# A change to a kernel

A Trainium2 kernel in raw Bass. Each change is traced through the code before it is run; then its result is given, and at the end why.

## The inputs

From the reference program:

~~~python
kernel_name = 'mk_lm_tower_d1_tok_ids768_r4_5d4cfe'
~~~

The reference program's inputs, by name, type and shape:

~~~text
x: int32 [16, 128]
mask_BS_i1_0: int32 [16, 128]
pos_BS: int32 [16, 128]
L0_tok_word_emb: float32 [30522, 192]
L0_tok_pos_emb: float32 [128, 192]
L0_tok_type_emb: float32 [2, 192]
L0_tok_gamma: float32 [192]
L0_tok_beta: float32 [192]
L0_attn_in_proj_weight: float32 [576, 192]
L0_attn_in_proj_bias: float32 [576]
L0_attn_logit_scale: float32 [12, 1, 1]
L0_attn_head_scale: float32 [12, 1, 1]
L0_attn_out_w: float32 [192, 192]
L0_attn_out_b: float32 [192]
L0_ffn_Wqk: float32 [192, 384]
L0_ffn_bqk: float32 [384]
L0_ffn_Wv: float32 [3, 192, 64]
L0_ffn_bv: float32 [3, 64]
L0_ffn_conv_w: float32 [64, 1, 3]
L0_ffn_conv_b: float32 [64]
L0_ffn_glob: float32 [4, 64]
L0_ffn_pos_bias: float32 [64, 64]
L0_ffn_Wg1: float32 [192, 32]
L0_ffn_bg1: float32 [32]
L0_ffn_Wg2: float32 [32, 3]
L0_ffn_bg2: float32 [3]
L0_ffn_Wp: float32 [192, 192]
L0_ffn_bp: float32 [192]
~~~

## The kernel

This version passes the check below. Parts that the changes do not touch are left out, as marked.

~~~python
from contextlib import ExitStack
import concourse.bass as bass
from concourse import mybir
ALU = mybir.AluOpType
ACT = mybir.ActivationFunctionType
AX = mybir.AxisListType
F32 = mybir.dt.float32
F32R = mybir.dt.float32r
F16 = mybir.dt.float16
BF16 = mybir.dt.bfloat16
I32 = mybir.dt.int32
U32 = mybir.dt.uint32
P = 128
# ... lines 14 to 17 left out
def block_kernel(nc, word_ids, type_ids, pos_ids, word_emb, pos_emb, type_emb, gamma, beta,
                 w_in, b_in, logit_scale, head_scale, w_out, b_out,
                 w_qk, b_qk, w_v, b_v, conv_w, conv_b, w_g1, b_g1, w_g2, b_g2, w_p, b_p,
                 h_scratch, out):
    C = word_emb.shape[1]
    T = word_ids.shape[1]
    H = logit_scale.shape[0]
    D = C // H
    L = out.shape[0]
    NPOS = P // L
    E = b_g2.shape[0]
    HD = C // E
    G1 = b_g1.shape[0]
    CB = C - P
    NG = 3
    J = H // 2
    U = L // 2
# ... lines 35 to 41 stand in the diff
            return ctx.enter_context(nc.sbuf_tensor(name, shape, dt))
        def pb(name, shape, dt=F32):
            return ctx.enter_context(nc.psum_tensor(name, shape, dt))
        def sem(name):
            return ctx.enter_context(nc.semaphore(name))
        def two(name, shape, dt=F32):
            return [sb(f"{name}{i}", shape, dt) for i in range(2)]
        ids_w = sb("ids_w", [P, T], I32)
        ids_t = sb("ids_t", [P, T], I32)
        type_f = sb("type_f", [P, T])
        pos_row_i = sb("pos_row_i", [P, T * P], I32)
        iota_p = sb("iota_p", [P, 1])
        pos_tab = sb("pos_tab", [P, C])
        type_tab = sb("type_tab", [P, 2, C])
# ... lines 56 to 60 left out
        beta_b = sb("beta_b", [P, C])
        ident = sb("ident", [P, P])
        ident_h = sb("ident_h", [P, P], F16)
        ident_b = sb("ident_b", [P, P], BF16)
        minus_half = sb("minus_half", [P, 2 * H])
        keep_in = sb("keep_in", [P, 4 * P], F16)
        eps = sb("eps", [P, 3])
        own_pos = sb("own_pos", [P, NPOS], F16)
        lscale = sb("lscale", [P, H])
        lscale_min = sb("lscale_min", [P, H])
        qk_scale = sb("qk_scale", [P, 2 * H])
        wi_f = sb("wi_f", [P, 2, NQKV])
        wi_hi = sb("wi_hi", [P, 2, NQKV], F32R)
        wi_lo = sb("wi_lo", [P, 2, NQKV], F32R)
# ... lines 75 to 83 stand in the diff
        mm_sel = sb("mm_sel", [P, J, P], F16)
        mm_lhs = sb("mm_lhs", [P, J, P], F16)
        causal = sb("causal", [P, 2, P], BF16)
        conv_c = sb("conv_c", [HD, 4])
        wg2_b = sb("wg2_b", [P, E, G1])
        bg2_b = sb("bg2_b", [P, E])
        word = sb("word", [P, T, C])
        h0 = sb("h0", [P, T, C])
        onehot = two("onehot", [P, P], BF16)
        emb_a = two("emb_a", [P, C])
        emb_b = two("emb_b", [P, C])
        st1 = two("st1", [P, 6])
        mv1 = two("mv1", [P, 2])
        ve1 = two("ve1", [P, 1])
# ... lines 98 to 101 left out
        ve2 = two("ve2", [P, 1])
        rs2 = two("rs2", [P, 1])
        xn = two("xn", [P, 2 * P])
        xt_hi = two("xt_hi", [P, 2, P], F32R)
        xt_lo = two("xt_lo", [P, 2, P], F32R)
        qkf = two("qkf", [P, 2 * C])
        sq = two("sq", [P, 2 * C])
        ssq = two("ssq", [P, 2 * H])
        ssc = two("ssc", [P, 2 * H])
        rno = two("rno", [P, 2 * H])
        rnk = two("rnk", [P, 2 * H])
        unit = two("unit", [P, 2 * C])
        qks = two("qks", [P, 2 * H, 4 * D], F16)
        qkt = two("qkt", [P, NG, 4, P], F16)
# ... lines 116 to 126 stand in the diff
        psC = pb("psC", [P, 512])
        psD = pb("psD", [P, 512])
        psS = pb("psS", [P, 2, 512])
        psT = pb("psT", [P, 2, 512])
        LAST = 6
        LO = LAST + 2
        s_ids = sem("ids_loaded")
        s_tabs = sem("tables_loaded")
        s_zero = sem("weights_zeroed")
        s_win = sem("w_in_loaded")
        s_w2 = sem("w2_loaded")
        s_wop = sem("w_out_loaded")
        s_misc = sem("misc_loaded")
        s_pc = sem("pool_constants")
# ... lines 141 to 146 left out
        s_one = sem("ones_columns")
# ... lines 148 to 151 left out
        s_ws = sem("w_out_scaled")
# ... lines 153 to 156 left out
        s_pos = sem("pos_rows_out")
# ... lines 158 to 166 left out
        s_lo = sem("x_lo_made")
        s_qk = sem("qk_done")
        s_qkv = sem("qkv_done")
        s_sq = sem("squares_done")
        s_ss = sem("square_sums")
        s_rn = sem("rnorm_done")
        s_unit = sem("unit_done")
        s_uh = sem("unit_hi")
        s_ul = sem("unit_lo")
        s_v = sem("v_copied")
        s_va = sem("v_augmented")
        s_tr = sem("qk_transposed")
        s_qkt = sem("qkt_copied")
        s_sc = sem("scores_done")
        s_mx = sem("max_done")
        s_mT = sem("max_transposed")
        s_nmt = sem("max_copied")
# ... lines 184 to 193 stand in the diff
        hb = word
        p_st = two("p_st", [P, 2, 6])
        p_mv = two("p_mv", [P, 2, 2])
        p_ve = two("p_ve", [P, 2])
        p_rs = two("p_rs", [P, 2])
        p_xn = two("p_xn", [P, 2, 2 * P])
        p_xh = two("p_xh", [P, 2, 2 * P], F32R)
        p_xl = two("p_xl", [P, 2, 2 * P], F32R)
        qk_all = sb("qk_all", [P, U, 4, 2 * P])
        q0_raw = [pos_row_i[0:HD, 2 * P * i:2 * P * (i + 1)].bitcast(F32) for i in range(2)]
        v_all = sb("v_all", [P, U * 2 * E, HD + 1])
        p_rl = two("p_rl", [P, 2, G1])
        p_rw = two("p_rw", [P, 2, E, G1])
        g_lg = sb("g_lg", [P, L * E])
# ... lines 208 to 225 left out
        p_ex = [x[:, 0:E].rearrange("p e a n -> p (e a) n") for x in et]
        p_pt = [x[:, E:2 * E].rearrange("p e a n -> p (e a) n") for x in et]
# ... lines 228 to 265 left out
        pX = [psA, psB]
        pQ = [psT, psS]
        pV = [psC, psD]
        pS = [psB[:, 0:2 * P], psS[:, 0, 0:2 * P], psS[:, 1, 0:2 * P]]
        pP = [psC, psD]
        pO = psT[:, 0, 0:2 * E * (HD + 1)].rearrange("p (i d) -> p i d", d=HD + 1)
        pR = psT[:, 1, 0:2 * C]
        pY = psA
        block = ctx.enter_context(nc.Block())
        def wait(eng, s, value):
            if not isinstance(value, int) or value > 0:
                eng.wait_ge(s, value)
        def steps(eng, stages, n, last, enter=None):
            lo = last + 2
            hi = lo + (n - lo) // 2 * 2
            def one(s):
                stages(s, s % 2, lambda off: 0 <= s - off < n)
            for s in range(lo):
                one(s)
            if enter:
                enter()
            with eng.Fori(lo, hi - 1, 2) as s:
                for k in range(2):
                    stages(s + k, (lo + k) % 2, lambda off: True)
            for s in range(hi, n + last):
# ... lines 291 to 298 stand in the diff
            sp.dma_start(pos_row_i[:], pos_ids.partition_broadcast(P)).then_inc(s_tabs, 16)
            sp.dma_start(type_tab[:].rearrange("p a c -> p (a c)"),
                         type_emb.rearrange("a c -> (a c)").partition_broadcast(P)).then_inc(s_tabs, 16)
            sp.dma_start(wi_f[:, 0, :], w_in[0:P, :]).then_inc(s_win, 16)
            sp.wait_ge(s_zero, 1)
# ... lines 304 to 315 stand in the diff
            for dst, src in ((slice(0, 2 * C), w_qk), (slice(3 * C, NW2), w_g1)):
                sp.dma_start(w2_f[:, 0, dst], src[0:P, :]).then_inc(s_w2, 16)
                sp.dma_start(w2_f[0:CB, 1, dst], src[P:C, :]).then_inc(s_w2, 16)
            for e in range(E):
                dst = slice(2 * C + e * HD, 2 * C + (e + 1) * HD)
                sp.dma_start(w2_f[:, 0, dst], w_v[e, 0:P, :]).then_inc(s_w2, 16)
                sp.dma_start(w2_f[0:CB, 1, dst], w_v[e, P:C, :]).then_inc(s_w2, 16)
            sp.dma_start(w2_f[CB:CB + 1, 1, 0:2 * C], b_qk.unsqueeze(0)).then_inc(s_w2, 16)
            sp.dma_start(w2_f[CB:CB + 1, 1, 2 * C:3 * C], b_v.rearrange("e d -> (e d)").unsqueeze(0)).then_inc(s_w2, 16)
            sp.dma_start(w2_f[CB:CB + 1, 1, 3 * C:NW2], b_g1.unsqueeze(0)).then_inc(s_w2, 16)
            sp.dma_start(conv_c[:, 0:3], conv_w.rearrange("c a k -> c (a k)")).then_inc(s_w2, 16)
            sp.dma_start(conv_c[:, 3:4], conv_b.unsqueeze(1)).then_inc(s_w2, 16)
            sp.dma_start(wg2_b[:].rearrange("p e g -> p (e g)"), w_g2.rearrange("e g -> (e g)").partition_broadcast(P)).then_inc(s_w2, 16)
            sp.dma_start(bg2_b[:], b_g2.partition_broadcast(P)).then_inc(s_w2, 16)
            def store_h1(t, b):
                wait(sp, s_h1, t + 1)
                sp.dma_start(h_scratch[bass.ts(t, P), :], h1t[b][:]).then_inc(s_st1[b], 16)
# ... lines 333 to 336 left out
            def load_rows(t0, t1, signal):
                for b in range(2):
                    sp.wait_ge(s_st1[b], 16 * ((t1 + 1 - b) // 2))
                rows = slice(NPOS * t0, NPOS * t1)
                sp.dma_start(hb[rows, :, :], src[rows, :, :]).then_inc(signal, 16)
            steps(sp, stages, T - 2, LAST)
            load_rows(0, T - 2, q_early)
            for t in range(T - 2, T):
                store_h1(t, t % 2)
            for t in range(T - 2, T):
                load_rows(t, t + 1, q_late)
            def store_out(u, b):
                wait(sp, q_o, u + 1)
                sp.dma_start(out[bass.ds(2 * u, 2), :, :].rearrange("a n c -> n a c"), p_o[b]).then_inc(s_out[b], 16)
# ... lines 351 to 353 left out
            steps(sp, stages2, U, 2)
            for b in range(2):
                sp.wait_ge(s_out[b], 16 * (U // 2))
        @block.gpsimd
        def _(pool):
            pool.iota(iota_p[:], pattern=[[0, 1]], base=0, channel_multiplier=1,
                      allow_small_or_imprecise_dtypes=True).then_inc(s_pc, 1)
            pool.memset(ident[:], 0.0).then_inc(s_pc, 1)
            pool.wait_ge(s_pc, 2)
            pool.affine_select(out=ident[:], in_=ident[:], compare_op=ALU.not_equal, fill=1.0, base=0,
# ... lines 364 to 402 left out
            def rnorm(t, b):
# ... lines 404 to 409 left out
                pool.tensor_tensor(rnk[b][:], rno[b][:], qk_scale[:], ALU.mult).then_inc(s_rn, 1)
            def unit_lo(t, b):
                wait(pool, s_uh, 2 * t + 2)
                u = unit[b][:].rearrange("p (h d) -> p h d", d=D)
                pool.tensor_tensor(qks[b][:, 0:H, D:2 * D], u[:, 0:H, :], qks[b][:, 0:H, 0:D], ALU.subtract).then_inc(s_ul, 1)
                pool.tensor_tensor(qks[b][:, H:2 * H, 2 * D:3 * D], u[:, H:2 * H, :], qks[b][:, H:2 * H, 0:D], ALU.subtract).then_inc(s_ul, 1)
# ... lines 416 to 438 left out
            steps(pool, stages, T, LAST)
            def gate(u, b):
                wait(pool, q_rl, u + 1)
                wait(pool, q_lg, u - 1)
                pool.tensor_tensor(p_rw[b][:], p_rl[b][:].unsqueeze(2).broadcast_to([P, 2, E, G1]),
                                   wg2_b[:].unsqueeze(1).broadcast_to([P, 2, E, G1]), ALU.mult).then_inc(q_gp, 1)
# ... lines 445 to 472 left out
        def _(act):
            act.dma_start(pos_tab[:], pos_emb).then_inc(s_tabs, 16)
            act.dma_start(ids_t[:], type_ids).then_inc(s_tabs, 16)
            act.dma_start(gamma_b[:], gamma.partition_broadcast(P)).then_inc(s_misc, 16)
            act.dma_start(beta_b[:], beta.partition_broadcast(P)).then_inc(s_misc, 16)
            act.dma_start(lscale[:], logit_scale.rearrange("h a b -> (h a b)").partition_broadcast(P)).then_inc(s_misc, 16)
            act.wait_ge(s_qsc, 1)
            act.activation(qk_scale[:, 0:H], lscale_min[:], ACT.Exp).then_inc(s_qsc, 1)
            act.wait_ge(s_win, 48)
            act.activation(wi_hi[:], wi_f[:], ACT.Copy).then_inc(s_wh, 1)
            def late_setup():
                act.wait_ge(s_w2, 16 * 17)
                act.activation(w2_hi[:], w2_f[:], ACT.Copy).then_inc(s_w2h, 1)
            def x_hi(t, b):
                wait(act, s_xT, t + 1)
                wait(act, s_qkv, t - 1)
                act.activation(xt_hi[b][:].rearrange("p a n -> p (a n)"), psA[:, 2 * P:4 * P], ACT.Copy).then_inc(s_hi, 1)
            def copy_qk(t, b):
# ... lines 491 to 500 stand in the diff
            def unit_hi(t, b, of_k):
                wait(act, s_unit, t + 1)
                wait(act, s_tr, 3 * (t - 1))
                u = unit[b][:].rearrange("p (h d) -> p h d", d=D)
                if isinstance(t, int) and t == 0:
                    act.wait_ge(s_qm, 4 * 4)
                if of_k:
                    to = qks[b][:, H:2 * H, 0:2 * D].rearrange("p h (a x) -> p h a x", x=D)
                else:
                    to = qks[b][:, 0:H, :].rearrange("p h (a x) -> p h a x", x=2 * D)[:, :, :, 0:D]
                act.activation(to, u[:, of_k * H:(of_k + 1) * H, :].unsqueeze(2).broadcast_to([P, H, 2, D]), ACT.Copy).then_inc(s_uh, 1)
            def copy_qkt(t, b, g):
                wait(act, s_tr, 3 * t + g + 1)
                wait(act, s_st, 3 * (t - 2) + g + 1)
                act.activation(qkt[b][:, g, :, :].rearrange("p a n -> p (a n)"), trb, ACT.Copy).then_inc(s_qkt, 1)
            def copy_max(t, b):
                wait(act, s_mT, t + 1)
                wait(act, s_st, 3 * (t - 1))
                act.activation(nmt[b][:], mtb, ACT.Copy).then_inc(s_nmt, 1)
            def exps(t, b, g):
                wait(act, s_st, 3 * t + g + 1)
                wait(act, s_pv, 3 * (t - 2) + g + 1)
# ... lines 523 to 532 stand in the diff
                        exps(s - 5, 1 - b, g)
                    if g == 0 and on(2):
                        squares(s - 2, b)
                    if g == 2 and on(1):
                        x_hi(s - 1, 1 - b)
                    if on(4):
                        copy_qkt(s - 4, b, g)
                    if g > 0 and on(3):
# ... lines 541 to 550 stand in the diff
            def p_hi(u, b):
                wait(act, q_xT, u + 1)
                wait(act, q_vg, u - 1)
                act.activation(p_xh[b][:].rearrange("p a n -> p (a n)"), pX[b][:], ACT.Copy).then_inc(q_hi, 1)
            def p_qkcopy(u, b):
                wait(act, q_qk, u + 1)
                to = qk_all[:, bass.ds(u, 1), :, :].rearrange("p o x n -> p (o x) n")
                f = float(HD) ** -0.5
                wait(act, q_cv, 2 * (u - 1))
                act.activation(q0_raw[b], pQ[b][0:HD, 0, 0:2 * P], ACT.Copy).then_inc(q_qe, 1)
                act.activation(to[0:HD, 0, :], pQ[b][0:HD, 0, 0:2 * P], ACT.Identity, bias=conv_c[:, 3:4], scale=conv_c[:, 1:2]).then_inc(q_qe, 1)
                act.activation(to[HD:P, 0, :], pQ[b][HD:P, 0, 0:2 * P], ACT.Copy).then_inc(q_qe, 1)
                act.activation(to[:, 1, :], pQ[b][:, 0, 2 * P:4 * P], ACT.Copy, scale=f).then_inc(q_qe, 1)
                act.activation(to[0:HD, 2, :], pQ[b][0:HD, 1, 0:2 * P], ACT.Copy).then_inc(q_qe, 1)
                act.activation(to[0:HD, 3, :], pQ[b][HD:P, 1, 0:2 * P], ACT.Copy, scale=f).then_inc(q_qe, 1)
            def p_vgcopy(u, b):
# ... lines 567 to 570 left out
                for a in range(2):
                    act.activation(v_all[:, bass.ds((2 * u + a) * E, E), 0:HD], vg[:, a, 0:C].rearrange("p (e d) -> p e d", e=E), ACT.Copy).then_inc(q_vc, 1)
# ... lines 573 to 591 left out
            def p_ptcopy(u, b):
                wait(act, q_pT, 2 * u + 1)
                wait(act, q_pv, u - 1)
                act.activation(p_pt[b][:, 0:3, :].rearrange("p a n -> p (a n)"), pP[0][:, 0:3 * P], ACT.Copy).then_inc(q_pa, 1)
            def p_ytcopy(u, b):
                wait(act, q_yT, u + 1)
                wait(act, q_pr, u - 1)
                act.activation(p_yt[b].rearrange("p a n -> p (a n)"), pY[:], ACT.Copy).then_inc(q_yt, 1)
# ... lines 600 to 602 left out
                if on(0):
                    p_exp(s, b, 0)
                if on(2):
                    p_ytcopy(s - 2, b)
                if on(0):
                    p_exp(s, b, 1)
                if on(1):
                    p_ptcopy(s - 1, 1 - b)
                if on(0):
                    p_exp(s, b, 2)
                if isinstance(s, int) and s == 0:
                    gate_exp_again()
            steps(act, stages3, U, 2)
        @block.vector
# ... lines 617 to 623 stand in the diff
            dve.memset(eps[:, 2:3], 1e-12)
            dve.memset(minus_half[:], -0.5).then_inc(s_zero, 1)
            dve.memset(keep_in[:], 1.0).then_inc(s_id, 1)
            dve.wait_ge(s_pc, 3)
            dve.tensor_copy(ident_h[:], ident[:]).then_inc(s_id, 1)
            dve.tensor_copy(ident_b[:], ident[:]).then_inc(s_id, 1)
            for b in range(2):
                dve.memset(qks[b][:].rearrange("p h x -> p (h x)").bitcast(U32), 0)
                dve.memset(nmx[b][:].bitcast(U32), 0)
            dve.memset(mm_own[:], MASK_K).then_inc(s_zero, 1)
# ... lines 634 to 647 stand in the diff
            def mask_columns():
                for b in range(2):
                    for h0_, f in ((0, MASK_Q), (H, MASK_K)):
                        dve.tensor_scalar(qks[b][:, h0_:h0_ + H, 3 * D:3 * D + NPOS],
                                          own_pos[:].unsqueeze(1).broadcast_to([P, H, NPOS]), f, None, ALU.mult).then_inc(s_qm, 1)
                    dve.memset(qks[b][:, 0:H, 3 * D + NPOS:3 * D + NPOS + 1], -MASK_Q).then_inc(s_qm, 1)
                    dve.memset(qks[b][:, H:2 * H, 3 * D + NPOS:3 * D + NPOS + 1], MASK_K).then_inc(s_qm, 1)
                    for p in range(2):
                        o = 64 * p + J
                        dve.tensor_scalar(nmx[b][:, o:o + NPOS], own_pos[:], MASK_Q, None, ALU.mult).then_inc(s_qm, 1)
                        dve.memset(nmx[b][:, o + NPOS:o + NPOS + 1], -MASK_Q).then_inc(s_qm, 1)
            mask_columns()
            dve.wait_ge(s_tabs, 64)
            dve.tensor_tensor(type_diff[:], type_tab[:, 1, :], type_tab[:, 0, :], ALU.subtract).then_inc(s_tb, 1)
# ... lines 662 to 666 left out
            dve.tensor_tensor(pos_rest[:, 0, :], pos_tab0[:], pos_parts[:, 0, :], ALU.subtract).then_inc(s_pp, 1)
            dve.wait_ge(s_pp, 2)
            dve.tensor_copy(pos_parts[:, 1, :], pos_rest[:, 0, :]).then_inc(s_pp, 1)
            dve.wait_ge(s_pp, 3)
            dve.tensor_tensor(pos_parts[:, 2, :], pos_rest[:, 0, :], pos_parts[:, 1, :], ALU.subtract).then_inc(s_pp, 1)
            def early_setup():
                dve.wait_ge(s_misc, 16 * 3)
                dve.tensor_scalar(lscale_min[:], lscale[:], LOG_SCALE_MAX, None, ALU.min).then_inc(s_qsc, 1)
                dve.memset(qk_scale[:, H:2 * H], KEY_SCALE).then_inc(s_qsc, 1)
                dve.wait_ge(s_wh, 1)
                dve.tensor_tensor(wi_lo[:], wi_f[:], wi_hi[:].bitcast(F32), ALU.subtract).then_inc(s_wl, 1)
            def mask_sums():
                dve.wait_ge(s_mm, 8)
                dve.tensor_tensor(mm_sum[:], mm_own[:, 0, :], mm_own[:, 1, :], ALU.add).then_inc(s_mm, 1)
# ... lines 681 to 688 stand in the diff
                dve.tensor_tensor(w2_lo[:], w2_f[:], w2_hi[:].bitcast(F32), ALU.subtract).then_inc(s_w2l, 1)
            def build_onehot(t, b):
                wait(dve, s_pos, t - 1)
                dve.tensor_scalar(onehot[b][:], pos_row_i[:, bass.ts(t, P)], iota_p[:, 0:1], None, ALU.is_equal).then_inc(s_oh, 1)
            def embed(t, b):
                if isinstance(t, int) and t < LO:
                    dve.wait_ge(s_word[t], 16)
                if not isinstance(t, int) or t >= 1:
                    wait(dve, s_nd, 2 * (t - 1) + 1)
                dve.scalar_tensor_tensor(emb_a[b][:], type_diff[:], type_f[:, bass.ds(t, 1)],
                                         word[:, bass.ds(t, 1), :].rearrange("p a c -> p (a c)"), ALU.mult, ALU.add).then_inc(s_e1, 1)
                if not isinstance(t, int) or t >= 1:
                    stats2_end(t - 1, 1 - b)
            def embed_rows(t, b):
                wait(dve, s_e1, 4 * t + 1)
                wait(dve, s_pos, t + 1)
                dve.tensor_tensor(emb_b[b][:], emb_a[b][:], psA[:, 0:C], ALU.add).then_inc(s_e1, 1)
# ... lines 706 to 711 left out
            def centre(t, b):
                wait(dve, s_e1, 4 * t + 4)
                dve.scalar_tensor_tensor(nrg[b][:], emb_b[b][:], mv1[b][:, 0:1], gamma_b[:], ALU.subtract, ALU.mult).then_inc(s_aff, 1)
            def normalise(t, b):
                wait(dve, s_ln1, 2 * t + 2)
                wait(dve, s_aff, 2 * t + 1)
                dve.scalar_tensor_tensor(h0[:, bass.ds(t, 1), :].rearrange("p a c -> p (a c)"), nrg[b][:], rs1[b][:, 0:1], beta_b[:],
                                         ALU.mult, ALU.add).then_inc(s_aff, 1)
# ... lines 720 to 730 left out
            def normalise2(t, b, more=None):
# ... lines 732 to 735 left out
                dve.tensor_scalar(xn[b][:, 0:C], h0[:, bass.ds(t, 1), :].rearrange("p a c -> p (a c)"), mv2[b][:, 0:1], rs2[b][:, 0:1],
                                  ALU.subtract, ALU.mult).then_inc(s_xn, 1)
            def x_lo(t, b):
                wait(dve, s_hi, t + 1)
                dve.tensor_tensor(xt_lo[b][:].rearrange("p a n -> p (a n)"), psA[:, 2 * P:4 * P],
                                  xt_hi[b][:].bitcast(F32).rearrange("p a n -> p (a n)"), ALU.subtract).then_inc(s_lo, 1)
            def square_sums(t, b):
                wait(dve, s_sq, t + 1)
                dve.tensor_reduce(ssq[b][:], sq[b][:].rearrange("p (h d) -> p h d", d=D), AX.X, ALU.add).then_inc(s_ss, 1)
                wait(dve, s_ss, 2 * t + 1)
                dve.tensor_scalar(ssc[b][:], ssq[b][:], 1e-24, None, ALU.max).then_inc(s_ss, 1)
            def units(t, b):
                wait(dve, s_rn, 2 * t + 2)
                wait(dve, s_ul, 2 * (t - 1))
                dve.tensor_tensor(unit[b][:].rearrange("p (h d) -> p h d", d=D), qkf[b][:].rearrange("p (h d) -> p h d", d=D),
                                  rnk[b][:].unsqueeze(2).broadcast_to([P, 2 * H, D]), ALU.mult).then_inc(s_unit, 1)
# ... lines 752 to 758 stand in the diff
                dst = nmx[b][:].rearrange("q (p x) -> q p x", p=2)[:, :, 2 * g:2 * g + 2]
                dve.tensor_reduce(dst, psS[:, :, 0:2 * P].rearrange("q p (j c) -> q p j c", j=2), AX.X, ALU.max,
# ... lines 761 to 771 stand in the diff
                    wait(dve, s_st1[b], (t - b) * 8)
                dve.tensor_tensor(h1t[b][:], psA[:, 0:C], h0[:, bass.ds(t, 1), :].rearrange("p a c -> p (a c)"), ALU.add).then_inc(s_h1, 1)
            dve.wait_ge(s_pc, 1)
            dve.wait_ge(s_misc, 16 * 3)
            def stages(s, b, on):
                if on(0):
                    if on(1):
                        stats2_waits(s - 1)
                    build_onehot(s, b)
                if on(1):
                    stats2(s - 1, 1 - b)
                if on(0):
                    embed(s, b)
# ... lines 785 to 817 left out
                if isinstance(s, int):
# ... lines 819 to 823 left out
                    if s == T + 1:
                        w2_setup()
            steps(dve, stages, T, LAST, lambda: dve.wait_ge(s_word[LO], 16 * (T - LO)))
# ... lines 827 to 834 left out
            def p_norm(u, b):
                wait(dve, q_rs, 2 * u + 2)
                wait(dve, q_xT, u - 1)
                for a in range(2):
                    dve.tensor_scalar(p_xn[b][:, a, 0:C], hb[:, bass.ds(2 * u + a, 1), :].rearrange("p a c -> p (a c)"), p_mv[b][:, a, 0:1],
                                      p_rs[b][:, a:a + 1], ALU.subtract, ALU.mult).then_inc(q_xn, 1)
# ... lines 841 to 844 left out
            def p_conv(u, b):
# ... lines 846 to 848 left out
                dve.scalar_tensor_tensor(c[:, :, 1:P], q0[:, :, 0:P - 1], conv_c[:, 0:1], c[:, :, 1:P], ALU.mult, ALU.add).then_inc(q_cv, 1)
                wait(dve, q_cv, 2 * u + 1)
                dve.scalar_tensor_tensor(c[:, :, 0:P - 1], q0[:, :, 1:P], conv_c[:, 2:3], c[:, :, 0:P - 1], ALU.mult, ALU.add).then_inc(q_cv, 1)
# ... lines 852 to 874 left out
            def bc(x):
                return x.unsqueeze(2).broadcast_to([P, L, E])
            def gate_softmax():
                dve.wait_ge(q_lg, U)
                dve.tensor_tensor(three(g_lb[:]), three(g_lg[:]), bg2_b[:].unsqueeze(1).broadcast_to([P, L, E]), ALU.add).then_inc(q_gd, 1)
# ... lines 880 to 883 left out
            def gate_probs():
# ... lines 885 to 887 left out
                dve.reciprocal(g_rs[:], g_sm[:]).then_inc(q_gd, 1)
                dve.wait_ge(q_gd, 5)
                dve.tensor_tensor(three(g_g[:]), three(g_ex[:]), bc(g_rs[:]), ALU.mult).then_inc(q_gd, 1)
            def gate_keep():
# ... lines 892 to 898 left out
                dve.tensor_tensor(g_ks[:].unsqueeze(2), g_kp[:, :, 0:1], g_kp[:, :, 2:3], ALU.add).then_inc(q_gd, 1)
                dve.wait_ge(q_gd, 10)
                dve.tensor_scalar(g_kp[:, :, 1:2], g_ks[:].unsqueeze(2), -1.0, 2.0, ALU.mult, ALU.add).then_inc(q_gd, 1)
            def gate_weights():
                dve.wait_ge(q_gd, 11)
                dve.wait_ge(q_ga, 2)
                dve.tensor_tensor(three(g_ek[:]), three(g_eg[:]), g_kp[:], ALU.mult).then_inc(q_gd, 1)
# ... lines 906 to 908 left out
                dve.reciprocal(g_er[:], g_es[:]).then_inc(q_gd, 1)
                dve.wait_ge(q_gd, 14)
                dve.tensor_tensor(three(g_w[:]), three(g_ek[:]), bc(g_er[:]), ALU.mult).then_inc(q_gd, 1)
# ... lines 912 to 919 left out
            def p_outs(u, b):
                wait(dve, q_pv, u + 1)
                dve.reciprocal(p_ri[b][:].unsqueeze(2), pO[:, :, HD:HD + 1]).then_inc(q_fc, 1)
# ... lines 923 to 925 left out
                dve.tensor_tensor(p_fc[b][:], p_ri[b][:], g_w[:, bass.ds(2 * E * u, 2 * E)], ALU.mult).then_inc(q_fc, 1)
                wait(dve, q_fc, 2 * u + 2)
                wait(dve, q_yT, u - 1)
                dve.tensor_tensor(p_y[b][:, :, 0:C].rearrange("p a (e d) -> p a e d", e=E),
                                  pO[:, :, 0:HD].rearrange("p (a e) d -> p a e d", a=2),
                                  p_fc[b][:].rearrange("p (a e) -> p a e", a=2).unsqueeze(3).broadcast_to([P, 2, E, HD]), ALU.mult).then_inc(q_y, 1)
# ... lines 932 to 954 left out
                    p_outs(s - 1, 1 - b)
            gate_softmax()
            steps(dve, stages3, U, 2)
        @block.tensor
        def _(pe):
            WARM_END = {4: 10, 5: 0}
            def keep_warm(bank, n, width=P):
                for _ in range(n):
                    pe.matmul(bank[:, 0:width], ident_h[:], keep_in[:, 0:width], start=True, stop=True)
            pe.wait_ge(s_pc, 3)
            pe.wait_ge(s_id, 3)
            keep_warm(psT[:, 0, :], 60)
            pe.wait_ge(s_pp, 4)
# ... lines 968 to 973 stand in the diff
            def x_transpose(t, b):
                wait(pe, s_xn, t + 1)
                wait(pe, s_e1, 4 * (t + 1) + 2 if not isinstance(t, int) else 4 * min(t + 1, T - 1) + 2)
                wait(pe, s_h1, t - 4)
                for c in range(2):
                    m = pe.transpose(psA[:, (c + 2) * P:(c + 3) * P], xn[b][:, c * P:(c + 1) * P], ident[:])
                m.then_inc(s_xT, 1)
            def qkv_parts(b):
                parts = [(xt_hi[b], wi_hi), (xt_hi[b], wi_lo), (xt_lo[b], wi_hi)]
                return [(x[:, c, :], w[:, c, :], k + c == 0, k == 2 and c == 1) for k, (x, w) in enumerate(parts) for c in range(2)]
            def qk_product(t, b):
                wait(pe, s_lo, t + 1)
                wait(pe, s_qc, t)
                if isinstance(t, int) and t == 0:
                    pe.wait_ge(s_wl, 1)
                    pe.wait_ge(s_one, 2)
                for x, w, first, last in qkv_parts(b):
                    m = pe.matmul(psC[:, 0:2 * C], x, w[:, 0:2 * C], start=first, stop=last)
# ... lines 992 to 1000 stand in the diff
                wait(pe, s_qkt, 3 * t + g)
                if g == 0:
                    wait(pe, s_nmt, t)
                for i in range(4):
                    h0_ = (i // 2) * H + 4 * g + 2 * (i % 2)
                    m = pe.transpose(trb[:, i * P:(i + 1) * P], qks[b][:, h0_:h0_ + 2, :].rearrange("p h x -> p (h x)"), ident_h[:])
                m.then_inc(s_tr, 1)
            def scores(t, b, g):
                wait(pe, s_qkt, 3 * t + g + 1)
                wait(pe, s_mx, 3 * t + g)
                for j in range(2):
                    for p in range(2):
                        r = slice(64 * p, 64 * p + 64)
# ... lines 1014 to 1017 left out
                pe.transpose(mtb, nmx[b][:], ident_h[:]).then_inc(s_mT, 1)
            def scores_t(t, b, g):
                wait(pe, s_nmt, t + 1)
                wait(pe, s_ex, 3 * t + g)
                if isinstance(t, int) and t + g == 0:
                    pe.wait_ge(s_mm, 10)
                for j in range(2):
                    for p in range(2):
                        r = slice(64 * p, 64 * p + 64)
                        rs = slice(64 * p, 64 * p + 3 * D)
                        o = psT[:, p, j * P:(j + 1) * P]
                        pe.matmul(o, mm_lhs[r, 2 * g + j, :], nmt[b][r, :], start=True, stop=False)
                        m = pe.matmul(o, qkt[b][rs, g, 2 + j, :], qkt[b][rs, g, j, :], start=False, stop=True)
                m.then_inc(s_st, 1)
# ... lines 1032 to 1057 stand in the diff
                    scores_t(s - 5, 1 - b, 0)
                if on(4):
                    transposes(s - 4, b, 0)
                if on(6):
                    project(s - 6, b)
                if on(5):
                    scores_t(s - 5, 1 - b, 1)
                    weighted(s - 5, 1 - b, 0)
                if on(4):
                    scores(s - 4, b, 0)
                    transposes(s - 4, b, 1)
                if on(0):
                    pos_rows(s, b)
# ... lines 1071 to 1083 left out
                    keep_warm(psT[:, 0, :], 14)
                if on(1):
                    qk_product(s - 1, 1 - b)
                elif isinstance(s, int) and s > T:
                    wait(pe, s_qc, T)
                    keep_warm(psC, 12)
                if on(4):
                    scores(s - 4, b, 2)
                if on(1):
                    v_product(s - 1, 1 - b)
                if on(4):
                    max_transpose(s - 4, b)
                if isinstance(s, int) and s in WARM_END:
                    wait(pe, s_qc, s)
# ... lines 1098 to 1105 stand in the diff
                wait(pe, q_xn, 2 * u + 2)
                if isinstance(u, int) and u == 0:
                    pe.wait_ge(s_h1, T)
                    pe.wait_ge(s_w2l, 1)
                    pe.wait_ge(s_cz, 1)
                wait(pe, q_lo, u - 1)
                for c in range(2):
                    for a in range(2):
                        o = 256 * c + P * a
                        m = pe.transpose(pX[b][:, o:o + P], p_xn[b][:, a, c * P:(c + 1) * P], ident[:])
                m.then_inc(q_xT, 1)
            def p_qkv(u, b):
                wait(pe, q_lo, u + 1)
                wait(pe, q_qe, 6 * (u - 1))
# ... lines 1120 to 1142 left out
            def p_scores(u, b, e):
# ... lines 1144 to 1147 left out
                for a in range(2):
                    col = slice(a * P, (a + 1) * P)
# ... lines 1150 to 1153 left out
            def p_pT(u, b):
                for i in range(2 * E):
# ... lines 1156 to 1160 left out
                    m = pe.transpose(pP[i // 3][:, (i % 3) * P:(i % 3 + 1) * P], p_ex[b][:, i, :], ident[:])
# ... lines 1162 to 1171 left out
            def p_yT(u, b):
                wait(pe, q_y, u + 1)
                wait(pe, q_yt, u)
                for c in range(2):
                    for a in range(2):
                        o = 256 * c + P * a
                        m = pe.transpose(pY[:, o:o + P], p_y[b][:, a, c * P:(c + 1) * P], ident[:])
# ... lines 1179 to 1186 left out
            def stages3(s, b, on):
# ... lines 1188 to 1190 left out
                if isinstance(s, int) and s < 2:
                    keep_warm(psA, 14)
# ... lines 1193 to 1198 left out
                if isinstance(s, int) and s == 0:
                    keep_warm(psA, 14)
                if isinstance(s, int) and s == 1:
                    keep_warm(psA, 14)
# ... lines 1203 to 1207 left out
            keep_warm(psA, 20)
# ... lines 1209 to 1212 left out
_INS = ['word_ids', 'type_ids', 'pos_ids', 'word_emb', 'pos_emb', 'type_emb', 'gamma', 'beta',
        'w_in', 'b_in', 'logit_scale', 'head_scale', 'w_out', 'b_out', 'w_qk', 'b_qk', 'w_v', 'b_v',
        'conv_w', 'conv_b', 'w_g1', 'b_g1', 'w_g2', 'b_g2', 'w_p', 'b_p']
def kernel(**inputs):
    import numpy as _np
    import concourse.bacc as _bacc
    from concourse import mybir as _mybir
    from concourse.bass_utils import run_bass_kernel_spmd as _run
    a = {k: _np.asarray(v) for k, v in inputs.items()}
    seqs, positions = a['x'].shape
    near = 128 // seqs
    def by_tile(ids):
        return ids.reshape(seqs, positions // near, near).transpose(1, 2, 0)
    laid = {
        'word_ids': by_tile(a['x']).reshape(-1, 128).T,
        'type_ids': by_tile(a['mask_BS_i1_0']).reshape(-1, 128).T,
        'pos_ids': by_tile(a['pos_BS']).reshape(-1),
# ... lines 1230 to 1236 stand in the diff
    order = _np.concatenate([_np.arange(hd) + hd * e for e in (0, 1, 3, 4, 2, 5)])
    laid['w_qk'] = a['L0_ffn_Wqk'][:, order]
    laid['b_qk'] = a['L0_ffn_bqk'][order]
    laid['w_g2'] = a['L0_ffn_Wg2'].T
    for name, key in (('w_v', 'Wv'), ('b_v', 'bv'), ('conv_w', 'conv_w'), ('conv_b', 'conv_b'), ('w_g1', 'Wg1'),
                      ('b_g1', 'bg1'), ('b_g2', 'bg2'), ('w_p', 'Wp'), ('b_p', 'bp')):
        laid[name] = a['L0_ffn_' + key]
    nc = _bacc.Bacc("TRN2", target_bir_lowering=False, num_devices=1)
    arrays, args = {}, []
    for name in _INS:
        x = _np.ascontiguousarray(laid[name])
        arrays[f"in_{name}"] = x
        args.append(nc.dram_tensor(f"in_{name}", x.shape, _mybir.dt.from_np(x.dtype), kind="ExternalInput").ap())
# ... lines 1250 to 1255 left out
~~~

## The check

Each version is built for the chip and then run in the instruction-level simulator with its race detector on. The run must end, and the outputs must be finite and agree with the reference within bounds. A version can fail by a data race, a semaphore race, a deadlock, NaN or inf, wrong values, a read of memory that it has not written, or a refusal by the build. The simulator fills memory that was never written with NaN and refuses most reads of bytes that still belong to an earlier tile.

## Change 1, to the kernel above

~~~diff
--- before.py
+++ after.py
@@ -35,7 +35,8 @@
     NQKV = 3 * C
     NW2 = 3 * C + G1
     DA = D + 1
-    WIDE = 3
+    SLOT = 32
+    HG = H // NG
     ctx = ExitStack()
     with ctx:
         def sb(name, shape, dt=F32):
@@ -75,9 +76,9 @@
         w2_f = sb("w2_f", [P, 2, NW2])
         w2_hi = sb("w2_hi", [P, 2, NW2], F32R)
         w2_lo = sb("w2_lo", [P, 2, NW2], F32R)
-        wo_f = sb("wo_f", [P, 2, C])
-        wo_s = sb("wo_s", [P, 2, C])
-        hs_col = sb("hs_col", [P, 2])
+        wo_f = sb("wo_f", [P, NG, C])
+        wo_s = sb("wo_s", [P, NG, C])
+        hs_col = sb("hs_col", [P, NG])
         wp_f = sb("wp_f", [P, 2, C])
         mm_own = sb("mm_own", [P, 2, P], F16)
         mm_sum = sb("mm_sum", [P, P], F16)
@@ -116,11 +117,12 @@
         nmx = two("nmx", [P, P], F16)
         nmt = two("nmt", [P, P], F16)
         vnew = two("vnew", [P, C])
-        vaug = two("vaug", [P, H + WIDE - 1, DA])
+        vaug = two("vaug", [P, H, SLOT])
         et = two("et", [P, J, 2, P])
-        rsum = two("rsum", [P, H])
-        oa = two("oa", [P, 2 * P])
-        ot = two("ot", [P, 2, P])
+        rsum = two("rsum", [P, NG * P])
+        pv_seen = sb("pv_seen", [P, 1])
+        rinv = two("rinv", [P, NG * P])
+        ot = two("ot", [P, NG, P])
         h1t = two("h1t", [P, C])
         psA = pb("psA", [P, 512])
         psB = pb("psB", [P, 512])
@@ -184,10 +186,9 @@
         s_st = sem("scores_t_done")
         s_ex = sem("exp_done")
         s_pv = sem("pv_done")
+        s_rb = sem("row_sums_spread")
         s_rc = sem("recip_done")
         s_oa = sem("attn_out_done")
-        s_oT = sem("attn_transposed")
-        s_ot = sem("attn_t_copied")
         s_pr = sem("proj_done")
         s_h1 = sem("h1_done")
         s_st1 = [sem(f"h1_stored_{i}") for i in range(2)]
@@ -291,8 +292,7 @@
                 one(s)
         trb = psB[:, 256:512].bitcast(F16)
         mtb = psB[:, 0:64].bitcast(F16)
-        pvw = psD[:, 256:256 + (H + WIDE - 1) * DA].rearrange("p (h d) -> p h d", d=DA)
-        pvo = pvw[:, 0:H, :]
+        pvt = psD[:, 0:NG * P]
         @block.sync
         def _(sp):
             sp.dma_start(ids_w[:], word_ids).then_inc(s_ids, 16)
@@ -304,12 +304,12 @@
             sp.dma_start(wi_f[0:CB, 1, :], w_in[P:C, :]).then_inc(s_win, 16)
             sp.dma_start(wi_f[CB:CB + 1, 1, :], b_in.unsqueeze(0)).then_inc(s_win, 16)
             sp.wait_ge(s_zero, 3)
-            sp.dma_start(wo_f[:, 0, :], w_out[0:P, :]).then_inc(s_wop, 16)
-            sp.dma_start(wo_f[0:CB, 1, :], w_out[P:C, :]).then_inc(s_wop, 16)
-            sp.dma_start(wo_f[CB:CB + 1, 1, :], b_out.unsqueeze(0)).then_inc(s_wop, 16)
-            hs16 = head_scale.rearrange("h a b -> h (a b)")
-            sp.dma_start(hs_col[:, 0:1], hs16[0:P // D, :].unsqueeze(1).broadcast_to([P // D, D, 1])).then_inc(s_wop, 16)
-            sp.dma_start(hs_col[0:CB, 1:2], hs16[P // D:H, :].unsqueeze(1).broadcast_to([H - P // D, D, 1])).then_inc(s_wop, 16)
+            wo_by_slot = w_out.rearrange("(g j d) c -> j d g c", g=NG, d=D)
+            for j in range(HG):
+                rows = slice(SLOT * j, SLOT * j + D)
+                sp.dma_start(wo_f[rows, :, :], wo_by_slot[j]).then_inc(s_wop, 16)
+                sp.dma_start(hs_col[rows, :], head_scale[j, :].partition_broadcast(D)).then_inc(s_wop, 16)
+            sp.dma_start(wo_f[D:DA, 0, :], b_out.unsqueeze(0)).then_inc(s_wop, 16)
             sp.dma_start(wp_f[:, 0, :], w_p[0:P, :]).then_inc(s_wop, 16)
             sp.dma_start(wp_f[0:CB, 1, :], w_p[P:C, :]).then_inc(s_wop, 16)
             sp.dma_start(wp_f[CB:CB + 1, 1, :], b_p.unsqueeze(0)).then_inc(s_wop, 16)
@@ -491,10 +491,11 @@
                 wait(act, s_qk, t + 1)
                 wait(act, s_unit, t - 1)
                 act.activation(qkf[b][:], psC[:, 0:2 * C], ACT.Copy).then_inc(s_qc, 1)
-            def squares(t, b):
+            def copy_v(t, b):
                 wait(act, s_qkv, t + 1)
                 wait(act, s_va, t - 1)
-                act.activation(vnew[b][:], psD[:, 0:C], ACT.Copy).then_inc(s_v, 1)
+                act.activation(vnew[b][:], psA[:, 0:C], ACT.Copy).then_inc(s_v, 1)
+            def squares(t, b):
                 wait(act, s_qc, t + 1)
                 wait(act, s_ss, 2 * (t - 1) - 1)
                 act.activation(sq[b][:], qkf[b][:], ACT.Square).then_inc(s_sq, 1)
@@ -523,10 +524,6 @@
                 act.activation(et[b][:, 2 * g:2 * g + 2, :, :].rearrange("q j p c -> q p j c"),
                                psT[:, :, 0:2 * P].rearrange("q p (j c) -> q p j c", j=2),
                                ACT.Exp, scale=1.0 / KEY_SCALE).then_inc(s_ex, 1)
-            def copy_ot(t, b):
-                wait(act, s_oT, t + 1)
-                wait(act, s_pr, t - 1)
-                act.activation(ot[b][:].rearrange("p a n -> p (a n)"), psA[:, 2 * P:4 * P], ACT.Copy).then_inc(s_ot, 1)
             def stages(s, b, on):
                 for g in range(NG):
                     if on(5):
@@ -541,10 +538,9 @@
                         unit_hi(s - 3, 1 - b, g - 1)
                 if on(1):
                     copy_qk(s - 1, 1 - b)
+                    copy_v(s - 1, 1 - b)
                 if on(4):
                     copy_max(s - 4, b)
-                if on(5):
-                    copy_ot(s - 5, 1 - b)
                 if isinstance(s, int) and s == LAST:
                     late_setup()
             steps(act, stages, T, LAST)
@@ -617,7 +613,7 @@
         def _(dve):
             dve.memset(wi_f[:, 1, :], 0.0).then_inc(s_zero, 1)
             dve.memset(w2_f[:, 1, :], 0.0).then_inc(s_zero, 1)
-            dve.memset(wo_f[:, 1, :], 0.0)
+            dve.memset(wo_f[:], 0.0)
             dve.memset(wp_f[:, 1, :], 0.0)
             dve.memset(hs_col[:], 1.0).then_inc(s_zero, 1)
             dve.memset(eps[:, 0:2], 1e-5)
@@ -634,14 +630,13 @@
             dve.memset(mm_sel[:], 0.0).then_inc(s_zero, 1)
             dve.memset(causal[:], 0.0).then_inc(s_zero, 1)
             for b in range(2):
-                for tile in (xn[b], oa[b]):
-                    dve.memset(tile[:, C:C + 1], 1.0)
-                    dve.memset(tile[:, C + 1:2 * P], 0.0)
+                dve.memset(xn[b][:, C:C + 1], 1.0)
+                dve.memset(xn[b][:, C + 1:2 * P], 0.0)
                 for tile in (p_xn[b], p_y[b]):
                     dve.memset(tile[:, :, C:C + 1], 1.0)
                     dve.memset(tile[:, :, C + 1:2 * P], 0.0)
-                dve.memset(vaug[b][:, 0:H, D:DA], 1.0)
-                dve.memset(vaug[b][:, H:H + WIDE - 1, :], 0.0)
+                dve.memset(vaug[b][:, :, D:DA], 1.0)
+                dve.memset(vaug[b][:, :, DA:SLOT], 0.0)
                 dve.memset(v_all[:, b * L * E // 2:(b + 1) * L * E // 2, HD:HD + 1], 1.0).then_inc(s_one, 1)
             dve.wait_ge(s_own, 1)
             dve.wait_ge(s_zero, 7)
@@ -681,8 +676,8 @@
                 dve.wait_ge(s_mm, 9)
                 dve.tensor_tensor(mm_lhs[:], mm_sel[:], mm_sum[:].unsqueeze(1).broadcast_to([P, J, P]), ALU.add).then_inc(s_mm, 1)
             def late_setup():
-                dve.wait_ge(s_wop, 16 * 8)
-                for c in range(2):
+                dve.wait_ge(s_wop, 16 * 12)
+                for c in range(NG):
                     dve.tensor_scalar(wo_s[:, c, :], wo_f[:, c, :], hs_col[:, c:c + 1], None, ALU.mult).then_inc(s_ws, 1)
             def w2_setup():
                 dve.wait_ge(s_w2h, 1)
@@ -752,7 +747,7 @@
             def augment_v(t, b):
                 wait(dve, s_v, t + 1)
                 wait(dve, s_pv, 3 * (t - 1))
-                dve.tensor_copy(vaug[b][:, 0:H, 0:D], vnew[b][:].rearrange("p (h d) -> p h d", d=D)).then_inc(s_va, 1)
+                dve.tensor_copy(vaug[b][:, :, 0:D], vnew[b][:].rearrange("p (h d) -> p h d", d=D)).then_inc(s_va, 1)
             def maxima(t, b, g):
                 wait(dve, s_sc, 3 * t + g + 1)
                 wait(dve, s_mT, t - 1)
@@ -761,11 +756,13 @@
                                   negate=True).then_inc(s_mx, 1)
             def attn_out(t, b):
                 wait(dve, s_pv, 3 * t + 3)
-                dve.reciprocal(rsum[b][:].unsqueeze(2), pvo[:, :, D:DA]).then_inc(s_rc, 1)
+                dve.memset(pv_seen[:], 0.0)
+                dve.stream_shuffle(rsum[b][:], pvt, [D] * SLOT).then_inc(s_rb, 1)
+                wait(dve, s_rb, t + 1)
+                dve.reciprocal(rinv[b][:], rsum[b][:]).then_inc(s_rc, 1)
                 wait(dve, s_rc, t + 1)
-                wait(dve, s_oT, t - 1)
-                dve.tensor_tensor(oa[b][:, 0:C].rearrange("p (h d) -> p h d", d=D), pvo[:, :, 0:D],
-                                  rsum[b][:].unsqueeze(2).broadcast_to([P, H, D]), ALU.mult).then_inc(s_oa, 1)
+                wait(dve, s_pr, t - 1)
+                dve.tensor_tensor(ot[b][:].rearrange("p g n -> p (g n)"), pvt, rinv[b][:], ALU.mult).then_inc(s_oa, 1)
             def residual(t, b):
                 wait(dve, s_pr, t + 1)
                 if not isinstance(t, int) or t >= 2:
@@ -968,6 +965,7 @@
             def pos_rows(t, b):
                 wait(pe, s_oh, t + 1)
                 wait(pe, s_h1, t - 5)
+                wait(pe, s_v, t - 1)
                 for k in range(3):
                     m = pe.matmul(psA[:, 0:C], onehot[b][:], pos_parts[:, k, :], start=(k == 0), stop=(k == 2))
                 m.then_inc(s_pos, 1)
@@ -992,9 +990,8 @@
                 m.then_inc(s_qk, 1)
             def v_product(t, b):
                 wait(pe, s_v, t)
-                wait(pe, s_oa, t - 3)
                 for x, w, first, last in qkv_parts(b):
-                    m = pe.matmul(psD[:, 0:C], x, w[:, 2 * C:3 * C], start=first, stop=last)
+                    m = pe.matmul(psA[:, 0:C], x, w[:, 2 * C:3 * C], start=first, stop=last)
                 m.then_inc(s_qkv, 1)
             def transposes(t, b, g):
                 wait(pe, s_ul, 2 * t + 2)
@@ -1032,26 +1029,21 @@
             def weighted(t, b, g):
                 wait(pe, s_ex, 3 * t + g + 1)
                 if g == 0:
-                    wait(pe, s_v, t + 4 if not isinstance(t, int) else min(t + 4, T))
+                    wait(pe, s_oa, t)
                     wait(pe, s_va, t + 1)
                 for j in range(2):
                     for p in range(2):
-                        h = 4 * g + 2 * j + p
-                        m = pe.matmul(pvw[:, h:h + WIDE, :], et[b][:, 2 * g + j, p, :], vaug[b][:, h:h + WIDE, :], start=True, stop=True)
+                        i = 2 * j + p
+                        m = pe.matmul(pvt[SLOT * i:SLOT * (i + 1), g * P:(g + 1) * P], vaug[b][:, HG * g + i, :],
+                                      et[b][:, 2 * g + j, p, :], start=True, stop=True)
                 m.then_inc(s_pv, 1)
-            def out_transpose(t, b):
+            def project(t, b):
                 wait(pe, s_oa, t + 1)
-                wait(pe, s_lo, t + 5 if not isinstance(t, int) else min(t + 5, T))
-                wait(pe, s_h1, t)
-                for c in range(2):
-                    m = pe.transpose(psA[:, (c + 2) * P:(c + 3) * P], oa[b][:, c * P:(c + 1) * P], ident[:])
-                m.then_inc(s_oT, 1)
-            def project(t, b):
-                wait(pe, s_ot, t + 1)
+                wait(pe, s_v, t + 5 if not isinstance(t, int) else min(t + 5, T))
                 if isinstance(t, int) and t == 0:
-                    pe.wait_ge(s_ws, 2)
-                for c in range(2):
-                    m = pe.matmul(psA[:, 0:C], ot[b][:, c, :], wo_s[:, c, :], start=(c == 0), stop=(c == 1))
+                    pe.wait_ge(s_ws, NG)
+                for c in range(NG):
+                    m = pe.matmul(psA[:, 0:C], ot[b][:, c, :], wo_s[:, c, :], start=(c == 0), stop=(c == NG - 1))
                 m.then_inc(s_pr, 1)
             def stages(s, b, on):
                 if on(5):
@@ -1098,8 +1090,6 @@
                     keep_warm(psC, WARM_END[s])
                 if isinstance(s, int) and s > T:
                     keep_warm(psC, 6)
-                if on(5):
-                    out_transpose(s - 5, 1 - b)
             steps(pe, stages, T, LAST)
             keep_warm(psC, 30, 4 * P)
             def p_xT(u, b):
@@ -1230,7 +1220,7 @@
         'word_emb': a['L0_tok_word_emb'], 'pos_emb': a['L0_tok_pos_emb'], 'type_emb': a['L0_tok_type_emb'],
         'gamma': a['L0_tok_gamma'], 'beta': a['L0_tok_beta'],
         'w_in': a['L0_attn_in_proj_weight'].T, 'b_in': a['L0_attn_in_proj_bias'],
-        'logit_scale': a['L0_attn_logit_scale'], 'head_scale': a['L0_attn_head_scale'],
+        'logit_scale': a['L0_attn_logit_scale'], 'head_scale': a['L0_attn_head_scale'].reshape(3, -1).T,
         'w_out': a['L0_attn_out_w'].T, 'b_out': a['L0_attn_out_b'],
     }
     hd = a['L0_ffn_Wqk'].shape[1] // 6
~~~

### Trace

1. The diff, hunk by hunk.
- Constants: `WIDE` goes; `SLOT = 32` and `HG = H // NG` come.
- SBUF: `wo_f`, `wo_s`, `hs_col` get NG columns; `vaug` becomes [P, H, SLOT]; `rsum` [P, 384]; `pv_seen`, `rinv` new; `oa` gone; `ot` [P, NG, P].
- Semaphores: `s_rb` in; `s_oT`, `s_ot` out.
- PSUM view: `pvt = psD[:, 0:NG*P]` replaces `pvw`/`pvo`.
- SP: `w_out` and `head_scale` load by slot.
- ACT: `copy_v` leaves `squares`, reads `psA`, runs at s-1; `copy_ot` goes.
- DVE: memsets, `late_setup`, `augment_v`, `attn_out`.
- PE: `pos_rows` gains an `s_v` wait, `v_product` moves to `psA`, `weighted` is transposed, `out_transpose` goes, `project` uses NG parts.
- Host: `head_scale` becomes `.reshape(3, -1).T`.

2. Shapes. `qks` holds 4D per head and two heads fill 128 columns in `transposes`, so D=16. `et[:, E:2*E]` with J=6 and `order` over six blocks of `hd` agree with E=3, HD=64, C=192, H=12, J=6, HG=4, DA=17. `pvt` is 384 fp32, 1536 bytes of a 2 KiB bank. It fits.

3. Load indices. `"(g j d) c -> j d g c"` takes row 64g+16j+d, head 4g+j, to partition 32j+d, column g. The host array is [j, g], value head 4g+j, and `head_scale[j, :].partition_broadcast(D)` is [16, 3] for `hs_col[rows, :]`. The DMA count is 4·2+1+3 = 12, matching `16 * 12`. `s_zero` 3 is raised by the `hs_col` memset, after `dve.memset(wo_f[:], 0.0)` on the same queue. The bias lands at partition 16, column 0, where `hs_col` stays 1. `late_setup` gives 3 increments of `s_ws`; `pe.wait_ge(s_ws, NG)` asks for 3.

4. Weighted product. lhsT is `vaug[b][:, 4g+i, :]` [128, 32], rhs is `et[b][:, 2g+j, p, :]` [128 keys, 128 queries], out is `pvt[32i:32i+32, 128g:128g+128]`. Head 4g+2j+p matches the old h. The Trainium skill's TensorE page allows output starts at 0/32/64/96 as column tiles. Does `start=True` for g=1 harm g=0? It clears bits, not data, and each product is one complete matmul, so nothing is left to accumulate. Row 16 gets the row sum from the ones column; rows 17 to 31 get zeros from `vaug[b][:, :, DA:SLOT]`. All 128 rows of all three groups are written before `s_pv` reaches 3t+3.

5. Normalising. `stream_shuffle(rsum, pvt, [16]*32)` copies row 16 to all 32 rows of its quadrant; the mask has 32 entries. The VectorE page lists a PSUM rate for STREAM_SHUFFLE, so the source memory is plausible. The reciprocal waits `s_rb` t+1, the product waits `s_rc` t+1. `tensor_tensor` has one PSUM input and one SBUF input. The product gives 1 at row 16 and 0·rinv = 0 in rows 17 to 31; `wo_s` row 16 of group 0 adds `b_out` once, and the other row-16 weights are zero. `pv_seen` is written only by DVE and never read; between two of its memsets DVE waits on later `s_rb` values.

6. `psD` reuse. `weighted(t, 0)` waits `s_oa` t, so `attn_out(t-1)` has read `pvt`. ACT no longer touches `psD`, and `v_product` has left it. `ot[b]` is rewritten after `wait(dve, s_pr, t - 1)`, which is `project(t-2)`. Phase two waits `s_h1` T before `psD` serves as `pV[1]`.

7. `psA`, one trip s=10. PE order: `project(4)`, `pos_rows(10)`, `x_transpose(9)`, `qk_product(9)`, `v_product(9)`; `x_transpose`'s call is left out, but `qk_product` needs its result through `s_lo`.
- `project(4)` waits `s_v` 9: `copy_v(8)` is done.
- `pos_rows(10)` waits `s_h1` 5, so `residual(4)` is done, and `s_v` 9.
- `x_transpose(9)` waits `s_e1` 42: `embed_rows(10)` is done.
- `v_product(9)` follows `qk_product(9)`, which waits `s_lo` 10, so both `x_hi(9)` and `x_lo(9)` have left the bank.
- `copy_v(9)` is followed by `project(5)` waiting `s_v` 10. The next DVE reader needs that project or `pos_rows(11)`, so no ACT/DVE bank overlap exists.
At s=1 `pos_rows(1)` waits 0; at s=2 it waits 1, `copy_v(0)`.

8. Tail. `out_transpose` carried `wait(pe, s_h1, t)`. Can `project(t)` now overwrite `psA[:, 0:C]` while `residual(t-1)` reads it, once `pos_rows` is gone? `project(t)` waits `s_oa` t+1. The DVE call order is left out. In the passing code, though, `attn_out(t)` needs the last `weighted(t, ·)`, which cannot be in the printed part before `pos_rows(t+5)`. That `pos_rows` waits `s_h1` t, which is `residual(t-1)`. Putting `attn_out(t)` ahead of `residual(t-1)` on DVE would have hung it. So `residual(t-1)` precedes `attn_out(t)` in the fixed stage body, and `s_oa` covers it. `project(T-5)` waits `s_v` min(T, T), so `copy_v(T-1)` is also done.

9. Deadlock through `copy_v`. It now runs in ACT trip t+1 and waits `s_va` t-1, `augment_v(t-2)`. The call site of `augment_v` is left out. Its `s_pv` wait and the old `weighted` wait on `s_v` bound it to offset 3 or 4.
- At offset 3, `augment_v(s-3)` needs `weighted(s-5, 2)`, which does not depend on `copy_v(s-1)`. No cycle.
- At offset 4, the old chain `pos_rows(s)` after `weighted(s-5, 0)` after v copy s-2 after `augment_v(s-4)` already forced `augment_v` before `embed_rows(s)`. The new `s_v` wait in `pos_rows` asks the same. One extra demand appears: `project(s-6)` needs `copy_v(s-2)`, so `augment_v(s-4)` would have to precede `residual(s-6)`. The printed lines do not settle that; it is a residual risk only.

10. ACT order. In trip s PE issues `qk_product(s-1)`, `scores(s-4, 2)`, `v_product(s-1)`, `max_transpose(s-4)`. ACT runs `copy_qkt` earlier, then `copy_qk(s-1)`, `copy_v(s-1)`, `copy_max(s-4)`: the same order, no crossing. `squares` loses its `s_qkv` wait but reads only `qkf`, guarded by `s_qc`. The parity of `vnew[1-b]` fits t=s-1.

11. Left-out names. A remaining use of `oa`, `pvo`, `s_oT` or `s_ot` would sit in unseen lines; every printed use is changed. SBUF growth is about 7.6 KiB net per partition, and the total cannot be formed.

12. Weighing. The riskiest new access is `project` writing `psA[:, 0:C]` without the old `s_h1` wait; `wait(pe, s_oa, t + 1)`, with the forced DVE order of step 8, closes it, and `wait(pe, s_v, t + 5 ...)` closes the `copy_v` side. What remains is the unseen place of `augment_v` and the shuffle's acceptance of a PSUM source. The forecast is a pass.

Verdict before the run: it passes the check (chance of passing: 80 in 100).

### Result

The version passed the check. It also gave the right result on a Trainium2 chip.

## Why change 1 passed

A near version failed with a data race:

~~~text
PsumBankConflict: PSUM bank conflict (core 0): Activation READ(psA) and the earlier PE WRITE(psA) both use PSUM bank 0, partitions 0-31, and nothing orders them: the earlier instruction is PE instruction #111 and engine Activation is only synchronized with PE instructions through #108.
Prior Instruction I-2637 :  PE Matmult out=[dt.float32@psA_set:[[512, 128], [1, 192]]] in=[dt.bfloat16@pos_parts_set+384:[[576, 128], [1, 192]], dt.bfloat16@onehot0_set:[[128, 128], [1, 128]]] start_tensor_calc=False stop_tensor_calc=True tile_size=(128, 128) tile_position=(0, 0)  update:S[pos_rows_out]++1
[cut]
~~~

From that version to this one:

~~~diff
--- before.py
+++ after.py
@@ -121,4 +121,5 @@
         et = two("et", [P, J, 2, P])
         rsum = two("rsum", [P, NG * P])
+        pv_seen = sb("pv_seen", [P, 1])
         rinv = two("rinv", [P, NG * P])
         ot = two("ot", [P, NG, P])
@@ -756,5 +757,5 @@
             def attn_out(t, b):
                 wait(dve, s_pv, 3 * t + 3)
-                dve.wait_ge(s_one, 2)
+                dve.memset(pv_seen[:], 0.0)
                 dve.stream_shuffle(rsum[b][:], pvt, [D] * SLOT).then_inc(s_rb, 1)
                 wait(dve, s_rb, t + 1)
@@ -965,4 +966,5 @@
                 wait(pe, s_oh, t + 1)
                 wait(pe, s_h1, t - 5)
+                wait(pe, s_v, t - 1)
                 for k in range(3):
                     m = pe.matmul(psA[:, 0:C], onehot[b][:], pos_parts[:, k, :], start=(k == 0), stop=(k == 2))
~~~

The riskiest spot is `psA[:, 0:C]`, where `v_product` now leaves V for ACT's `copy_v` to read, and which `pos_rows` overwrites. PE issues `v_product(t-2)` in trip t-1 and `pos_rows(t)` in trip t. `wait(pe, s_v, t - 1)` holds the latter until `copy_v(t-2)` has finished.

The near version lacks that ordering line in `pos_rows`; it also has `dve.wait_ge(s_one, 2)` where this version has the `pv_seen` memset in `attn_out`, which does not touch `psA`. Its message names an Activation read of psA and the PE write at #111, which reads `pos_parts` and `onehot0` and increments `pos_rows_out`: the third `pos_rows` matmul. ACT is synchronized only through #108, three matmuls earlier, so the reader is likely `copy_v`, released by the last `v_product` matmul.

Once `project` runs, its wait on `s_v` at t+5 already covers `copy_v(s-2)` before `pos_rows(s)`. In trips 2 to 5 there is no `project`. In trips 4 and 5 `scores(s - 4, b, 0)`, issued before `pos_rows`, waits for a `copy_qkt` that ACT issues after `copy_v(s-2)`. In trips 2 and 3 no such wait is printed, and the new wait protects the read. Before the change V sat in psD, and `weighted` waited on `s_v`.

The deciding rule is in the message and the Trainium skill's PSUM page: two engines on one bank and quadrant must be ordered. That page says such a collision on the chip raises an error and mostly gives readers wrong data. The near version on the chip: not run.

The trace in hindsight. The forecast was right. Step 7 decided it: it traced the bank in trip s=10, checked s=1 and s=2 apart, and found that at s=2 `pos_rows` waits for `copy_v(0)`, the ordering the near version lacks. Step 12 named another access, `project` writing `psA[:, 0:C]`, as the riskiest.

Steps 8 and 9 rested on left-out DVE call sites, and step 5 called the shuffle's PSUM source only "plausible". The pass settles for the checker that the shuffle is accepted and that `augment_v`'s place makes no cycle. The correct chip run shows the shuffle works there too. Neither the `psA` race nor a hang is in this version.

To carry over. When a product moves into a PSUM bank that other stages reuse, check that each later PE write to it waits for the new reader, and test the first pipeline trips separately, where a later stage's wait that covers the steady state is still absent.
